# Query/key norm reciprocal-root moved from GpSimd to the Vector engine, with the scaling step placed one trip later

A Trainium2 kernel in raw Bass, reviewed for correctness before it was run.

## The reference

~~~python
import numpy as np
import jax
import jax.numpy as jnp
def _softmax(x, axis=-1):
    return jax.nn.softmax(x, axis=axis)
def _gelu(x):
    return jax.nn.gelu(x, approximate=True)
def _silu(x):
    return jax.nn.silu(x)
def _sigmoid(x):
    return jax.nn.sigmoid(x)
def _layernorm(x, axis=-1, eps=1e-05):
    m = jnp.mean(x, axis=axis, keepdims=True)
    v = jnp.var(x, axis=axis, keepdims=True)
    return (x - m) / jnp.sqrt(v + eps)
def _scatter_add(tgt, idx, src, axis=0):
    return tgt.at[idx].add(src)
def _segment_sum(src, seg, n):
    return jax.ops.segment_sum(src, seg, n)
kernel_name = 'mk_prb_d1_jaxref_r8_6dbaef'
def setup_inputs(seed: int=0):
    np.random.seed(seed)
    _w = jnp.asarray
    def _L0_attn_setup():
        import jax, jax.numpy as jnp
        import numpy as np
        B, S, E, H = (4, 128, 128, 16)
        D = E // H
        NEG_INF = -1000000000.0
        def _xavier(key, shape, fan_in, fan_out):
            a = (6.0 / (fan_in + fan_out)) ** 0.5
            return jax.random.uniform(key, shape, jnp.float32, -a, a)
        key = jax.random.key(seed)
        kx, kq, kk, kv, ko = jax.random.split(key, 5)
        x = jax.random.normal(kx, (B, S, E), jnp.float32)
        Wq = _xavier(kq, (H, D, D), D, D)
        Wk = _xavier(kk, (H, D, D), D, D)
        Wv = _xavier(kv, (H, D, D), D, D)
        W_O = _xavier(ko, (E, E), E, E)
        return {'x': x, 'Wq': Wq, 'Wk': Wk, 'Wv': Wv, 'W_O': W_O}
    _L0_attn_in = _L0_attn_setup()
    def _L0_ffn_setup():
        import jax, jax.numpy as jnp
        import numpy as np
        DIM = 128
        DEPTH = 6
        HEADS = 16
        DIM_HEAD = 64
        WINDOW = 32
        INNER = HEADS * DIM_HEAD
        DIM_INNER = int(DIM * 4 * 2 / 3)
        QK_SCALE = 8.0
        def shift_tokens(t):
            a, s = jnp.split(t, 2, -1)
            s = jnp.pad(s, ((0, 0), (1, 0), (0, 0)))[:, :-1]
            return jnp.concatenate([a, s], -1)
        def l2norm(t):
            return t / jnp.maximum(jnp.linalg.norm(t, axis=-1, keepdims=True), 1e-12)
        def rotate_half(x):
            x1, x2 = jnp.split(x, 2, -1)
            return jnp.concatenate([-x2, x1], -1)
        def rotary_tables(n):
            half = jnp.arange(0, DIM_HEAD, 2, dtype=jnp.float32)
            inv_freq = 1.0 / 10000.0 ** (half / DIM_HEAD)
            t = jnp.arange(n, dtype=jnp.float32)
            freqs = t[:, None] * inv_freq[None, :]
            freqs = jnp.concatenate([freqs, freqs], -1)
            base_scale = (half + 0.4 * DIM_HEAD) / (1.4 * DIM_HEAD)
            power = (t - n // 2) / (WINDOW // 2)
            scale = base_scale[None, :] ** power[:, None]
            scale = jnp.concatenate([scale, scale], -1)
            return (freqs, scale)
        def local_attention(q, k, v):
            b, h, n, d = q.shape
            w = WINDOW
            nw = n // w
            bq = q.reshape(b, h, nw, w, d)
            bk = k.reshape(b, h, nw, w, d)
            bv = v.reshape(b, h, nw, w, d)
            def look(t):
                p = jnp.pad(t, ((0, 0), (0, 0), (1, 0), (0, 0), (0, 0)))
                return jnp.concatenate([p[:, :, :nw], p[:, :, 1:]], axis=3)
            bk2, bv2 = (look(bk), look(bv))
            seq = jnp.arange(n).reshape(nw, w)
            seq_p = jnp.pad(seq, ((1, 0), (0, 0)), constant_values=-1)
            jt = jnp.concatenate([seq_p[:nw], seq_p[1:]], axis=1)
            it = seq[:, :, None]
            jb = jt[:, None, :]
            mask = (it < jb) | (it > jb + w) | (jb == -1)
            sim = jnp.einsum('bhwie,bhwje->bhwij', bq, bk2) * QK_SCALE
            sim = jnp.where(mask, -jnp.finfo(sim.dtype).max, sim)
            attn = jax.nn.softmax(sim, -1)
            out = jnp.einsum('bhwij,bhwje->bhwie', attn, bv2)
            return out.reshape(b, h, n, d)
        def attn_layer(x, Wqkv, qs, ksc, Wo):
            b, n, _ = x.shape
            qkv = x @ Wqkv
            q, k, v = jnp.split(qkv, 3, -1)
            sh = lambda t: t.reshape(b, n, HEADS, DIM_HEAD).transpose(0, 2, 1, 3)
            q, k, v = (sh(q), sh(k), sh(v))
            q = l2norm(q) * qs
            k = l2norm(k) * ksc
            freqs, scale = rotary_tables(n)
            cos, sin = (jnp.cos(freqs), jnp.sin(freqs))
            q = q * cos * scale + rotate_half(q) * sin * scale
            inv = 1.0 / scale
            k = k * cos * inv + rotate_half(k) * sin * inv
            out = local_attention(q, k, v)
            out = out.transpose(0, 2, 1, 3).reshape(b, n, INNER)
            return out @ Wo
        def ffn_layer(x, g, bln, W1, b1, W2, b2):
            mu = x.mean(-1, keepdims=True)
            var = ((x - mu) ** 2).mean(-1, keepdims=True)
            xn = (x - mu) / jnp.sqrt(var + 1e-05) * g + bln
            hg = xn @ W1 + b1
            a, gate = jnp.split(hg, 2, -1)
            return a * jax.nn.gelu(gate, approximate=False) @ W2 + b2
        key = jax.random.key(seed)
        ks = jax.random.split(key, 8)
        B, N = (2, 256)
        init = lambda k, shape: jax.random.normal(k, shape, jnp.float32) * 0.02
        return {'x': jax.random.normal(ks[0], (B, N, DIM), jnp.float32), 'Wqkv': init(ks[1], (DEPTH, DIM, 3 * INNER)), 'q_scale': jnp.ones((DEPTH, DIM_HEAD), jnp.float32), 'k_scale': jnp.ones((DEPTH, DIM_HEAD), jnp.float32), 'Wo': init(ks[2], (DEPTH, INNER, DIM)), 'ln_g': jnp.ones((DEPTH, DIM), jnp.float32), 'ln_b': jnp.zeros((DEPTH, DIM), jnp.float32), 'W1': init(ks[3], (DEPTH, DIM, 2 * DIM_INNER)), 'b1': jnp.zeros((DEPTH, 2 * DIM_INNER), jnp.float32), 'W2': init(ks[4], (DEPTH, DIM_INNER, DIM)), 'b2': jnp.zeros((DEPTH, DIM), jnp.float32)}
    _L0_ffn_in = _L0_ffn_setup()
    _d = {'L0_attn_x': _L0_attn_in['x'], 'L0_attn_Wq': _L0_attn_in['Wq'], 'L0_attn_Wk': _L0_attn_in['Wk'], 'L0_attn_Wv': _L0_attn_in['Wv'], 'L0_attn_W_O': _L0_attn_in['W_O'], 'L0_ffn_Wqkv': _L0_ffn_in['Wqkv'], 'L0_ffn_q_scale': _L0_ffn_in['q_scale'], 'L0_ffn_k_scale': _L0_ffn_in['k_scale'], 'L0_ffn_Wo': _L0_ffn_in['Wo'], 'L0_ffn_ln_g': _L0_ffn_in['ln_g'], 'L0_ffn_ln_b': _L0_ffn_in['ln_b'], 'L0_ffn_W1': _L0_ffn_in['W1'], 'L0_ffn_b1': _L0_ffn_in['b1'], 'L0_ffn_W2': _L0_ffn_in['W2'], 'L0_ffn_b2': _L0_ffn_in['b2']}
    _x0 = _d['L0_attn_x']
    _d['L0_attn_x'] = jax.random.normal(jax.random.fold_in(jax.random.key(seed), 1), (2, 1024, 128), dtype=_x0.dtype)
    del _x0
    return _d
def reference(L0_attn_x, L0_attn_Wq, L0_attn_Wk, L0_attn_Wv, L0_attn_W_O, L0_ffn_Wqkv, L0_ffn_q_scale, L0_ffn_k_scale, L0_ffn_Wo, L0_ffn_ln_g, L0_ffn_ln_b, L0_ffn_W1, L0_ffn_b1, L0_ffn_W2, L0_ffn_b2):
    def _L0_attn_ref(x, Wq, Wk, Wv, W_O):
        import jax, jax.numpy as jnp
        import numpy as np
        B, S, E, H = (4, 128, 128, 16)
        D = E // H
        NEG_INF = -1000000000.0
        def _xavier(key, shape, fan_in, fan_out):
            a = (6.0 / (fan_in + fan_out)) ** 0.5
            return jax.random.uniform(key, shape, jnp.float32, -a, a)
        b, s, e = x.shape
        h = Wq.shape[0]
        d = e // h
        xh = x.reshape(b, s, h, d).transpose(0, 2, 1, 3)
        Q = jnp.einsum('bhsd,hde->bhse', xh, Wq)
        K = jnp.einsum('bhsd,hde->bhse', xh, Wk)
        V = jnp.einsum('bhsd,hde->bhse', xh, Wv)
        scale = 1.0 / jnp.sqrt(jnp.asarray(d, x.dtype))
        scores = jnp.einsum('bhsd,bhtd->bhst', Q, K) * scale
        causal = jnp.tril(jnp.ones((s, s), bool))
        scores = jnp.where(causal, scores, NEG_INF)
        attn = jax.nn.softmax(scores, axis=-1)
        out = jnp.einsum('bhst,bhtd->bhsd', attn, V)
        cat = out.transpose(0, 2, 1, 3).reshape(b, s, e)
        scrambled = cat.transpose(0, 2, 1).reshape(b, s, e)
        return scrambled @ W_O
    def _L0_ffn_ref(x, Wqkv, q_scale, k_scale, Wo, ln_g, ln_b, W1, b1, W2, b2):
        import jax, jax.numpy as jnp
        import numpy as np
        DIM = 128
        DEPTH = 6
        HEADS = 16
        DIM_HEAD = 64
        WINDOW = 32
        INNER = HEADS * DIM_HEAD
        DIM_INNER = int(DIM * 4 * 2 / 3)
        QK_SCALE = 8.0
        def shift_tokens(t):
            a, s = jnp.split(t, 2, -1)
            s = jnp.pad(s, ((0, 0), (1, 0), (0, 0)))[:, :-1]
            return jnp.concatenate([a, s], -1)
        def l2norm(t):
            return t / jnp.maximum(jnp.linalg.norm(t, axis=-1, keepdims=True), 1e-12)
        def rotate_half(x):
            x1, x2 = jnp.split(x, 2, -1)
            return jnp.concatenate([-x2, x1], -1)
        def rotary_tables(n):
            half = jnp.arange(0, DIM_HEAD, 2, dtype=jnp.float32)
            inv_freq = 1.0 / 10000.0 ** (half / DIM_HEAD)
            t = jnp.arange(n, dtype=jnp.float32)
            freqs = t[:, None] * inv_freq[None, :]
            freqs = jnp.concatenate([freqs, freqs], -1)
            base_scale = (half + 0.4 * DIM_HEAD) / (1.4 * DIM_HEAD)
            power = (t - n // 2) / (WINDOW // 2)
            scale = base_scale[None, :] ** power[:, None]
            scale = jnp.concatenate([scale, scale], -1)
            return (freqs, scale)
        def local_attention(q, k, v):
            b, h, n, d = q.shape
            w = WINDOW
            nw = n // w
            bq = q.reshape(b, h, nw, w, d)
            bk = k.reshape(b, h, nw, w, d)
            bv = v.reshape(b, h, nw, w, d)
            def look(t):
                p = jnp.pad(t, ((0, 0), (0, 0), (1, 0), (0, 0), (0, 0)))
                return jnp.concatenate([p[:, :, :nw], p[:, :, 1:]], axis=3)
            bk2, bv2 = (look(bk), look(bv))
            seq = jnp.arange(n).reshape(nw, w)
            seq_p = jnp.pad(seq, ((1, 0), (0, 0)), constant_values=-1)
            jt = jnp.concatenate([seq_p[:nw], seq_p[1:]], axis=1)
            it = seq[:, :, None]
            jb = jt[:, None, :]
            mask = (it < jb) | (it > jb + w) | (jb == -1)
            sim = jnp.einsum('bhwie,bhwje->bhwij', bq, bk2) * QK_SCALE
            sim = jnp.where(mask, -jnp.finfo(sim.dtype).max, sim)
            attn = jax.nn.softmax(sim, -1)
            out = jnp.einsum('bhwij,bhwje->bhwie', attn, bv2)
            return out.reshape(b, h, n, d)
        def attn_layer(x, Wqkv, qs, ksc, Wo):
            b, n, _ = x.shape
            qkv = x @ Wqkv
            q, k, v = jnp.split(qkv, 3, -1)
            sh = lambda t: t.reshape(b, n, HEADS, DIM_HEAD).transpose(0, 2, 1, 3)
            q, k, v = (sh(q), sh(k), sh(v))
            q = l2norm(q) * qs
            k = l2norm(k) * ksc
            freqs, scale = rotary_tables(n)
            cos, sin = (jnp.cos(freqs), jnp.sin(freqs))
            q = q * cos * scale + rotate_half(q) * sin * scale
            inv = 1.0 / scale
            k = k * cos * inv + rotate_half(k) * sin * inv
            out = local_attention(q, k, v)
            out = out.transpose(0, 2, 1, 3).reshape(b, n, INNER)
            return out @ Wo
        def ffn_layer(x, g, bln, W1, b1, W2, b2):
            mu = x.mean(-1, keepdims=True)
            var = ((x - mu) ** 2).mean(-1, keepdims=True)
            xn = (x - mu) / jnp.sqrt(var + 1e-05) * g + bln
            hg = xn @ W1 + b1
            a, gate = jnp.split(hg, 2, -1)
            return a * jax.nn.gelu(gate, approximate=False) @ W2 + b2
        for i in range(DEPTH):
            x = attn_layer(shift_tokens(x), Wqkv[i], q_scale[i], k_scale[i], Wo[i]) + x
            x = ffn_layer(shift_tokens(x), ln_g[i], ln_b[i], W1[i], b1[i], W2[i], b2[i]) + x
        return x
    x = L0_attn_x
    xn = _layernorm(x, axis=-1)
    x = x + _L0_attn_ref(xn, L0_attn_Wq, L0_attn_Wk, L0_attn_Wv, L0_attn_W_O) + _L0_ffn_ref(xn, L0_ffn_Wqkv, L0_ffn_q_scale, L0_ffn_k_scale, L0_ffn_Wo, L0_ffn_ln_g, L0_ffn_ln_b, L0_ffn_W1, L0_ffn_b1, L0_ffn_W2, L0_ffn_b2)
    return x
_drawn_inputs = setup_inputs
def setup_inputs(seed=0):
    import zlib
    import numpy as np
    out = dict(_drawn_inputs(seed))
    spreads = {'L0_ffn_q_scale': (1.0, 0.6),
     'L0_ffn_k_scale': (1.0, 0.6),
     'L0_ffn_ln_g': (1.0, 0.6),
     'L0_ffn_ln_b': (0.0, 0.8),
     'L0_ffn_b1': (0.0, 0.8),
     'L0_ffn_b2': (0.0, 0.1)}
    factors = {'L0_ffn_W1': 3.713, 'L0_ffn_W2': 3.644}
    for name, (base, spread) in spreads.items():
        noise = np.random.default_rng([zlib.crc32(name.encode()), seed]).standard_normal(out[name].shape)
        drawn = base * np.exp(spread * noise) if base else spread * noise
        out[name] = jnp.asarray(drawn.astype(out[name].dtype))
    for name, factor in factors.items():
        out[name] = (out[name] * factor).astype(out[name].dtype)
    return out
~~~

## The kernel before

This version passed the check below.

Parts that the change does not touch are left out, as marked.

~~~python
from contextlib import ExitStack
import numpy as np
import concourse.bass as bass
from concourse import mybir
F32 = mybir.dt.float32
BF16 = mybir.dt.bfloat16
I32 = mybir.dt.int32
ALU = mybir.AluOpType
ACT = mybir.ActivationFunctionType
AX_X = mybir.AxisListType.X
P = 128
BANK = 512
PAIR = 2 * BANK
EPS = 1e-5
NORM_FLOOR = 1e-12
MASKED = -1e30
RSQRT_MAGIC = float(0x5F3759DF)
A_HEADS = 16
A_DIM = 8
A_SLOT = 32
A_PER_GROUP = P // A_SLOT
A_GROUPS = A_HEADS // A_PER_GROUP
HEADS = 16
HEAD_DIM = 64
HALF = HEAD_DIM // 2
WINDOW = 32
SIM_SCALE = 8.0
INNER = HEADS * HEAD_DIM
CHUNKS = INNER // P
WPT = P // WINDOW
GROUP = 4
# ... lines 32 to 61 left out
class Once:
    def __init__(self, engine):
        self.engine, self.passed = engine, {}
    def wait_ge(self, sem, value):
        if value > self.passed.get(sem.name, 0):
            self.passed[sem.name] = value
            self.engine.wait_ge(sem, value)
class Count:
    def __init__(self):
        self.n = 0
    def up(self, by=1):
        self.n += by
        return by
SEMAPHORES = """x_in x_in1 ident_in masks_in wa_in wout_in tabs_in w0_in w1_in qk_in v_in gain0_in gain1_in ones_out
parts0_out parts1_out xa_in rows_out ya_out ya_back out_done
ln_step x_norm masks_b wdiag ones_set a_xT a_xnT a_proj a_hi a_rest a_mid a_lo a_vproj a_va va_set
a_sc a_max a_mstep a_mlo a_mT a_mrows a_wsc a_exp a_gather a_acc a_accT a_recip a_cat a_out a_y
tab_c tab_s halves_set zero_xs zero_xf row_in xsT xs_ready proj raw sq ss_sum newton rn rc sw rs rot tk tq kt_ready qt_ready kp
sc mx sub v_proj v_ready vw_first ex sm recip p_norm pT pt pv ot wo x_attn
f_stat f_mv f_var f_rstd xf_norm f_nT xft h gel u_one u f_out x_ff final""".split()
def build(nc, ins, out, scratch, parts_dram, rows_dram):
    x, consts = ins["x"], ins["consts"]
    batches, seq, dim = x.shape
    layers = ins["Wqkv"].shape[0]
    tiles = seq // P
    all_tiles = batches * tiles
    ff = ins["W2"].shape[1]
    ff_rows = [min(P, ff - P * c) for c in range((ff + P - 1) // P)]
    nf = len(ff_rows)
    assert dim == P and 64 <= ff_rows[-1] < P and ins["Wqkv"].shape[2] == 3 * INNER
# ... lines 92 to 94 left out
    with ExitStack() as ctx:
        def sb(name, shape, dt=F32):
            return ctx.enter_context(nc.sbuf_tensor(name, shape, dt))
        S = {name: ctx.enter_context(nc.semaphore(name)) for name in SEMAPHORES}
        banks = ctx.enter_context(nc.psum_tensor("banks", [P, 4, PAIR], F32))
        ARENA = 37 * PAIR + 8
        arena = sb("arena", [P, ARENA])
        used_words = {"A": 0, "F": 0}
        def carve(owner, words):
            at = used_words[owner]
            used_words[owner] = at + words
            assert used_words[owner] <= ARENA
            return arena[:, at:at + words]
        ident = sb("ident", [P, P])[:, :]
        MASKS = 4 * P + 4 * WINDOW
        cst_b = sb("cst_b", [P, MASKS], BF16)
        ident_b = cst_b[:, 0:P]
        mask_rows, mask_cols, pick = cst_b[:, P:2 * P], cst_b[:, 2 * P:3 * P], cst_b[:, 3 * P:4 * P]
        win_b = sb("win_b", [P, 2, 8, 2 * WINDOW], BF16)
        base_c, base_s = sb("base_c", [P, tiles, 2, HEAD_DIM]), sb("base_s", [P, tiles, 2, HEAD_DIM])
        X = sb("X", [P, all_tiles, P])
        RS = 2 * HEADS
        rs_h, rs_t, rs_g, minus_half = sb("rs_h", [P, RS], I32), sb("rs_t", [P, RS]), sb("rs_g", [P, RS]), sb("minus_half", [P, GROUP])
        stats = sb("stats", [P, 6])
        mean_var = sb("mean_var", [P, all_tiles, 2])
        ln_v, ln_r, ln_m = sb("ln_v", [P, all_tiles]), sb("ln_r", [P, all_tiles]), sb("ln_m", [P, GROUP])
        w_qkv = sb("w_qkv", [P, 3 * INNER])
        w_o = [sb(f"w_o{s}", [P, CHUNKS, P]) for s in range(2)]
        w_1 = [sb(f"w_1{s}", [P, 2 * ff]) for s in range(2)]
        w_2 = [sb(f"w_2{s}", [P, nf, P]) for s in range(2)]
        vecs = [sb(f"vecs{s}", [P, 2 + 2 * nf]) for s in range(2)]
        qk_gain = sb("qk_gain", [P, 2, HEAD_DIM])
        tab_cl, tab_sl = sb("tab_cl", [P, tiles, 2, HEAD_DIM]), sb("tab_sl", [P, tiles, 2, HEAD_DIM])
        ss, rn = [[sb(f"{name}{i}", [P, 2 * HEADS]) for i in range(2)] for name in ("ss", "rn")]
        mx_t, sm_t, rs_o = sb("mx_t", [P, HEADS]), sb("sm_t", [P, HEADS]), [sb(f"rs_o{i}", [P, HEADS]) for i in range(2)]
        PARTS = 3
        ROWS = A_DIM * PARTS * PARTS
        RING = 3 * A_PER_GROUP
        a_groups = batches * A_GROUPS
        MAX_UNITS, WEIGH_UNITS = [], []
# ... lines 135 to 140 left out
        UNITS = len(WEIGH_UNITS)
        last_unit = [max(u for u in range(UNITS) if WEIGH_UNITS[u][0] == t) for t in range(tiles)]
        units = a_groups * UNITS
        LEAD = UNITS + 8
        MAXIMA_AT, TAIL = 2, 10
        QS = [carve("A", seq // 2).bitcast(BF16) for _ in range(RING)]
        KS = [carve("A", seq // 2).bitcast(BF16) for _ in range(RING)]
# ... lines 148 to 154 left out
        M_ROWS = A_PER_GROUP * PARTS * tiles
# ... lines 156 to 161 left out
        VA = carve("A", tiles * A_HEADS * A_SLOT).rearrange("p (t h d) -> p t h d", h=A_HEADS, d=A_SLOT)
# ... lines 163 to 172 left out
        PT = stack(CHUNKS, P)
        Xs = [stack(GROUP, P) for half in range(halves)]
        PB, QT = stack(HEADS, 2 * WINDOW), stack(CHUNKS, P)
# ... lines 176 to 178 left out
        KT = [stack(CHUNKS, WINDOW + P) for _ in range(2)]
        V = [stack(INNER) for _ in range(2)]
        Vw = [stack(WPT, INNER // 2) for _ in range(3)]
        OT = stack(CHUNKS, P)
        xf_n, xf_T = stack(GROUP, P), stack(GROUP * P)
        gel, uT = xf_n.rearrange("p t d -> p (t d)"), stack(nf, GROUP * P)
        YA = qk_sq.rearrange("p m (t d) -> p (m t) d", d=P)
        xf_in = [ctx.enter_context(nc.semaphore(f"xf{i}")) for i in range(halves)]
        vw_in = [ctx.enter_context(nc.semaphore(f"vw{i}")) for i in range(3)]
        stack_in = [ctx.enter_context(nc.semaphore(f"stack{i}")) for i in range(RING)]
        rows_in = [ctx.enter_context(nc.semaphore(f"rows{i}")) for i in range(RING)]
# ... lines 190 to 241 left out
        FF = 9
# ... lines 243 to 272 left out
        def tensor_program(e):
# ... lines 274 to 385 left out
            def shift_in(G):
# ... lines 387 to 390 left out
                for k in range(GROUP):
                    last = e.transpose(ps[:, P * k:P * (k + 1)], X[:, b * tiles + half * GROUP + k, :], ident)
                last.then_inc(S["xsT"], 1)
            def project(n):
                l, b, t = of_tile(n)
                for m in range(2):
                    ps = pair("proj", n, m)
                    w.wait_ge(S["qk_in"], 16 * (l + 1))
                    w.wait_ge(S["xs_ready"], 2 * (n // GROUP) + 2)
                    for c in range(2):
                        at = m * INNER + BANK * c
                        last = e.matmul(ps[:, BANK * c:BANK * (c + 1)], xsT[b][:, P * t:P * (t + 1)], w_qkv[:, at:at + BANK],
                                        start=True, stop=True)
                    last.then_inc(S["proj"], 1)
            def turn(n):
                for m, name in ((1, "tk"), (0, "tq")):
                    ps = pair(name, n)
                    w.wait_ge(S["rot"], 2 * n + 2 - m)
                    for c in range(CHUNKS):
                        last = e.transpose(ps[:, P * c:P * (c + 1)], qk_rot[n % 3][:, m, P * c:P * (c + 1)], ident)
                    last.then_inc(S[name], 1)
            def score(n):
                l, b, t = of_tile(n)
                ps = pair("sc", n)
                for half in range(2):
                    r = slice(64 * half, 64 * half + 64)
                    e.matmul(ps[:, BANK * half:BANK * (half + 1)], pick[r, :],
                             win_b[r, int(t == 0), :, :].rearrange("p c k -> p (c k)"), start=True, stop=True)
                w.wait_ge(S["kt_ready"], n + 1)
                w.wait_ge(S["qt_ready"], n + 1)
                w.wait_ge(S["kp"], n + 1)
                for c in range(CHUNKS):
                    for half in range(2):
# ... lines 424 to 431 left out
            def project_v(n):
                l, b, t = of_tile(n)
                ps = pair("v", n)
                w.wait_ge(S["xs_ready"], 2 * (n // GROUP) + 2)
                w.wait_ge(S["v_in"], 16 * (l + 1))
                w_v = w_qkv[:, 2 * INNER:3 * INNER].rearrange("p (i hp d) -> p hp i d", hp=2, d=P)
# ... lines 438 to 514 left out
                if 0 <= s - 1 < n_tiles:
                    project_v(s - 1)
                if 0 <= s - 3 < n_tiles:
                    weights_turn(s - 3)
                if s % GROUP == GROUP - 1 and s + 1 < n_tiles:
                    shift_in((s + 1) // GROUP)
                if s >= FF and k == 0 and G > 0:
                    ff_down(G - 1)
                if s >= FF and G < n_groups and k == 3:
                    ff_up(G)
        def vector_program(e):
            w = Once(e)
            ln_step = Count()
            def ln_rsqrt(n, sem, count):
                y, v, h, t = ln_r[:, 0:n], ln_v[:, 0:n], rs_h[:, 0:n], rs_t[:, 0:n]
                w.wait_ge(sem, count.n)
                e.tensor_scalar(h, v.bitcast(I32), 1, None, ALU.logical_shift_right).then_inc(sem, count.up())
                w.wait_ge(sem, count.n)
                e.tensor_scalar(y.bitcast(I32), h, -1.0, RSQRT_MAGIC, ALU.mult, ALU.add).then_inc(sem, count.up())
                for _ in range(3):
                    w.wait_ge(sem, count.n)
                    e.tensor_tensor(t, y, y, ALU.mult).then_inc(sem, count.up())
                    w.wait_ge(sem, count.n)
                    e.scalar_tensor_tensor(out=t, in0=t, scalar=-0.5, in1=v, op0=ALU.mult, op1=ALU.mult).then_inc(sem, count.up())
                    w.wait_ge(sem, count.n)
                    e.scalar_tensor_tensor(out=y, in0=t, scalar=1.5, in1=y, op0=ALU.add, op1=ALU.mult).then_inc(sem, count.up())
                w.wait_ge(sem, count.n)
            def a_split(b, m):
# ... lines 543 to 547 left out
            def a_maximum(k):
# ... lines 549 to 553 left out
                e.tensor_reduce(m_neg[g % 2][:, qt, j0:j0 + many],
                                banks[:, pair_of["a_sc", k], :].rearrange("p (j n) -> p j n", j=many)[:, :, 0:n],
                                AX_X, ALU.max, negate=True).then_inc(S["a_max"], 1)
            def a_maxima_split(g):
                m = m_neg[g % 2].rearrange("p t j -> p j t")
                mp = m_parts[g % 2]
                w.wait_ge(S["a_max"], (g + 1) * UNITS)
                w.wait_ge(S["a_mT"], max(0, g - 1))
                e.tensor_copy(mp[:, :, 0, :], m).then_inc(S["a_mstep"], 1)
                w.wait_ge(S["a_mstep"], 3 * g + 1)
# ... lines 564 to 569 left out
            def a_group_cat(g):
# ... lines 571 to 576 left out
                e.tensor_tensor(
                    cat[:, b * tiles:(b + 1) * tiles, :].rearrange("p t (g j d) -> p t g j d", j=A_PER_GROUP, d=A_DIM)[:, :, g % A_GROUPS],
                    psv[:, :, :, 0:A_DIM], a_sum.unsqueeze(3).to_broadcast([P, tiles, A_PER_GROUP, A_DIM]),
                    ALU.mult).then_inc(S["a_cat"], 1)
            def a_output(b):
                w.wait_ge(S["a_out"], b + 1)
# ... lines 583 to 585 left out
                e.tensor_tensor(ya.rearrange("p t d -> p (t d)"), banks[:, pair_of["a_out", b], :],
                                xa.rearrange("p t d -> p (t d)"), ALU.add).then_inc(S["a_y"], 1)
            for b in range(batches):
                w.wait_ge(S["x_in" if b == 0 else "x_in1"], 16)
                xb = X[:, b * tiles:(b + 1) * tiles, :]
                for i in range(tiles):
                    w.wait_ge(S["ln_step"], ln_step.n)
                    e.bn_stats(stats[:, :], xb[:, i, :]).then_inc(S["ln_step"], ln_step.up())
                    w.wait_ge(S["ln_step"], ln_step.n)
                    e.bn_aggr(mean_var[:, i, :], stats[:, :]).then_inc(S["ln_step"], ln_step.up())
                w.wait_ge(S["ln_step"], ln_step.n)
                e.tensor_scalar(ln_v[:, 0:tiles], mean_var[:, 0:tiles, 1], EPS, None, ALU.add).then_inc(S["ln_step"], ln_step.up())
                ln_rsqrt(tiles, S["ln_step"], ln_step)
                for i in range(tiles):
                    e.tensor_scalar(xb[:, i, :], xb[:, i, :], mean_var[:, i, 0:1], ln_r[:, i:i + 1], ALU.subtract,
                                    ALU.mult).then_inc(S["x_norm"], 1)
                w.wait_ge(S["x_norm"], (b + 1) * tiles)
                if b == 0:
# ... lines 604 to 622 left out
                    for m in range(2):
                        a_split(g // A_GROUPS + 1, m)
                g, at = s // UNITS - 1, s % UNITS
                if g >= 0:
                    if at == 5:
                        a_group_cat(g)
                    if at == 9 and g % A_GROUPS == A_GROUPS - 1:
                        a_output(g // A_GROUPS)
            w.wait_ge(S["ya_out"], 16 * batches)
            w.wait_ge(S["a_y"], batches)
            def norms(n):
                w.wait_ge(S["sq"], 2 * n + 2)
                w.wait_ge(S["rn"], max(0, n - 1))
                e.tensor_reduce(ss[n % 2][:, :], qk_sq.rearrange("p m (h d) -> p (m h) d", d=HEAD_DIM), AX_X, ALU.add
                                ).then_inc(S["ss_sum"], 1)
            def scale(n):
                w.wait_ge(S["rn"], n + 1)
                for m in (1, 0):
                    w.wait_ge(S["rs"], 2 * n + 2 - m)
                    to = qk_rot[n % 3][:, m, :].rearrange("p (h d) -> p h d", d=HEAD_DIM)
                    e.tensor_tensor(to, to, rn[n % 2][:, HEADS * m:HEADS * (m + 1)].unsqueeze(2).to_broadcast([P, HEADS, HEAD_DIM]),
                                    ALU.mult).then_inc(S["rot"], 1)
            def residual(n):
                l, b, t = of_tile(n)
                xt = X[:, b * tiles + t, :]
                w.wait_ge(S["wo"], n + 1)
                if l:
                    w.wait_ge(S["x_ff"], n // GROUP - batches * halves + 1)
                e.tensor_tensor(xt, banks[:, pair_of["wo", n], 0:P], xt, ALU.add).then_inc(S["x_attn"], 1)
            def sums(n):
                w.wait_ge(S["ex"], n + 1)
                w.wait_ge(S["p_norm"], max(0, n - 1))
                e.tensor_reduce(sm_t[:, :], PB, AX_X, ALU.add).then_inc(S["sm"], 1)
                w.wait_ge(S["sm"], n + 1)
                e.reciprocal(rs_o[n % 2][:, :], sm_t[:, :]).then_inc(S["recip"], 1)
# ... lines 658 to 661 left out
            def subtract(n):
                sc = banks[:, pair_of["sc", n], :].rearrange("p (h k) -> p h k", k=2 * WINDOW)
                w.wait_ge(S["sc"], n + 1)
                w.wait_ge(S["sub"], n)
                e.tensor_reduce(mx_t[:, :], sc, AX_X, ALU.max).then_inc(S["mx"], 1)
                w.wait_ge(S["mx"], n + 1)
                w.wait_ge(S["pT"], n)
# ... lines 669 to 671 left out
            def rotate(n):
                l, b, t = of_tile(n)
                w.wait_ge(S["tab_c"], l + 1)
                w.wait_ge(S["tk"], max(0, n - 2))
                w.wait_ge(S["tq"], max(0, n - 2))
                for m in range(2):
                    w.wait_ge(S["raw"], 2 * n + m + 1)
                    e.tensor_tensor(qk_rot[n % 3][:, m, :].rearrange("p (h d) -> p h d", d=HEAD_DIM),
                                    banks[:, pair_of["proj", n, m], :].rearrange("p (h d) -> p h d", d=HEAD_DIM),
                                    tab_cl[:, t, m, :].unsqueeze(1).to_broadcast([P, HEADS, HEAD_DIM]),
                                    ALU.mult).then_inc(S["rc"], 1)
            def ff_stats(G):
                half = G % halves
                w.wait_ge(xf_in[half], 48 * (G // halves + 1))
                w.wait_ge(S["row_in"], 16 * rows_passed(G - 1))
                w.wait_ge(S["xf_norm"], GROUP * G)
                for i in range(GROUP):
# ... lines 689 to 692 left out
            def ff_gate(G):
                l, b, half = of_group(G)
                w.wait_ge(S["u_one"], 1)
                for c, n in enumerate(ff_rows):
                    w.wait_ge(S["gel"], nf * G + c + 1)
                    w.wait_ge(S["f_out"], G)
                    e.scalar_tensor_tensor(out=uT[0:n, c, :], in0=banks[0:n, pair_of["f3", G, c], 0:BANK],
                                           scalar=vecs[l % 2][0:n, 2 + c:3 + c], in1=gel[0:n, :], op0=ALU.add,
                                           op1=ALU.mult).then_inc(S["u"], 1)
            def ff_residual(G):
                l, b, half = of_group(G)
                xg = X[:, b * tiles + half * GROUP:b * tiles + (half + 1) * GROUP, :]
                w.wait_ge(S["f_out"], G + 1)
                w.wait_ge(S["x_attn"], GROUP * (G + 1))
                if half + 1 < halves:
                    w.wait_ge(S["row_in"], 16 * rows_passed(G))
                e.tensor_tensor(xg, banks[:, pair_of["f4", G], 0:BANK].rearrange("p (t d) -> p t d", d=P), xg,
                                ALU.add).then_inc(S["x_ff"], 1)
            for s in range(steps):
                G, k = (s - FF) // GROUP, (s - FF) % GROUP
                ff_here = s >= FF and G < n_groups
                if s >= FF and k == 1 and G > 0:
                    ff_residual(G - 1)
                if 0 <= s - 3 < n_tiles:
                    subtract(s - 3)
                if 0 <= s - 1 < n_tiles:
                    norms(s - 1)
                if s < n_tiles:
                    rotate(s)
                if 0 <= s - 5 < n_tiles:
                    residual(s - 5)
                if 0 <= s - 3 < n_tiles:
                    sums(s - 3)
                    normalise(s - 3)
                if 0 <= s - 1 < n_tiles:
                    scale(s - 1)
                if ff_here and k == 1:
                    ff_stats(G)
                if ff_here and k == 3:
                    ff_gate(G)
            w.wait_ge(S["ya_back"], 16)
            for t0 in range(0, all_tiles, GROUP):
                g = slice(t0, t0 + GROUP)
                w.wait_ge(S["x_ff"], n_groups - (all_tiles - t0) // GROUP + 1)
                e.tensor_tensor(YA[:, g, :], X[:, g, :], YA[:, g, :], ALU.add).then_inc(S["final"], 1)
        def scalar_program(e):
            w = Once(e)
            def a_copy_x(b):
# ... lines 741 to 764 left out
            def a_exp(s):
                g, kt, j0, many, apart = unit_of(s, WEIGH_UNITS)
                n, quad = seq - P * kt, g * tiles + kt
                w.wait_ge(S["a_wsc"], s + 1)
                w.wait_ge(S["a_gather"], max(0, quad - 1))
                e.activation(pt_ring[quad % 2][:, j0:j0 + many, 0:n],
                             banks[:, pair_of["a_wsc", s], :].rearrange("p (j n) -> p j n", j=many)[:, :, 0:n], ACT.Exp,
                             scale=float(A_DIM) ** -0.5).then_inc(S["a_exp"], 1)
            def a_copy_sums(g):
                w.wait_ge(S["a_gather"], (g + 1) * tiles)
# ... lines 775 to 797 left out
            w.wait_ge(S["ya_out"], 16 * batches)
            w.wait_ge(S["zero_xs"], batches)
            def shift_in(G):
                l, b, half = of_group(G)
                c0 = half * GROUP * P
                ps = banks[:, pair_of["xsT", G], :]
                w.wait_ge(S["xsT"], G + 1)
                w.wait_ge(S["v_proj"], max(0, GROUP * (G - 2)))
                w.wait_ge(S["proj"], max(0, 2 * GROUP * (G - 2)))
                e.copy(xsT[b][0:64, c0:c0 + GROUP * P], ps[0:64, 0:GROUP * P]).then_inc(S["xs_ready"], 1)
                e.copy(xsT[b][64:P, c0 + 1:c0 + 1 + GROUP * P], ps[64:P, 0:GROUP * P]).then_inc(S["xs_ready"], 1)
            def project(n):
                raw = qk_raw[n % 2]
                for m in range(2):
                    w.wait_ge(S["proj"], 2 * n + m + 1)
                    if n >= 2:
                        w.wait_ge(S["sw"], 4 * (n - 1))
                    e.copy(raw[:, m, :], banks[:, pair_of["proj", n, m], :]).then_inc(S["raw"], 1)
                w.wait_ge(S["ss_sum"], n)
                for m in range(2):
                    w.wait_ge(S["raw"], 2 * n + m + 1)
                    e.activation(qk_sq[:, m, :], raw[:, m, :], ACT.Square).then_inc(S["sq"], 1)
            def turn(n):
                l, b, t = of_tile(n)
                tk = banks[:, pair_of["tk", n], :].rearrange("p (c q) -> p c q", q=P)
                w.wait_ge(S["tk"], n + 1)
                w.wait_ge(S["sc"], max(0, n - 1))
                e.copy(KT[n % 2][:, :, WINDOW:WINDOW + P], tk).then_inc(S["kt_ready"], 1)
                w.wait_ge(S["sc"], n)
                if (n + 1) % tiles:
                    e.copy(KT[(n + 1) % 2][:, :, 0:WINDOW], tk[:, :, P - WINDOW:P]).then_inc(S["kp"], 1)
                else:
                    e.memzero(KT[(n + 1) % 2][:, :, 0:WINDOW]).then_inc(S["kp"], 1)
                w.wait_ge(S["tq"], n + 1)
                e.copy(QT.rearrange("p c q -> p (c q)"), banks[:, pair_of["tq", n], :]).then_inc(S["qt_ready"], 1)
            def values(n):
                w.wait_ge(S["v_proj"], n + 1)
# ... lines 835 to 838 left out
            def exponents(n):
                w.wait_ge(S["sub"], n + 1)
                e.activation(PB, PB, ACT.Exp, scale=SIM_SCALE).then_inc(S["ex"], 1)
            def weights(n):
                w.wait_ge(S["pT"], n + 1)
# ... lines 844 to 863 left out
            def ff_gelu(G):
                l, b, half = of_group(G)
                w.wait_ge(S[f"w{l % 2}_in"], 16 * (4 + 3 * nf + 1) * (l // 2 + 1))
                for c, n in enumerate(ff_rows):
# ... lines 868 to 870 left out
                    e.activation(gel[0:n, :], banks[0:n, pair_of["f3", G, c], BANK:PAIR], ACT.Gelu,
                                 bias=vecs[l % 2][0:n, 2 + nf + c:3 + nf + c]).then_inc(S["gel"], 1)
            e.memzero(KT[0][:, :, 0:WINDOW]).then_inc(S["kp"], 1)
            shift_in(0)
            for s in range(steps):
# ... lines 876 to 887 left out
                if 0 <= s - 1 < n_tiles:
                    values(s - 1)
                if 0 <= s - 3 < n_tiles:
                    weights(s - 3)
                if s % GROUP == GROUP - 1 and s + 1 < n_tiles:
                    shift_in((s + 1) // GROUP)
                if ff_here and k == 2:
                    ff_norm(G)
                if ff_here and k == 3:
                    ff_gelu(G)
        def gpsimd_program(e):
            w = Once(e)
            newton = Count()
            e.memset(minus_half[:, :], -0.5).then_inc(S["halves_set"], 1)
            e.memset(VA, 0.0).then_inc(S["va_set"], 1)
            w.wait_ge(S["va_set"], 1)
            e.memset(VA[:, :, :, A_DIM:A_DIM + 1], 1.0).then_inc(S["va_set"], 1)
            w.wait_ge(S["va_set"], 2)
            w.wait_ge(S["wa_in"], 48)
            w.wait_ge(S["masks_in"], 16)
            for m in range(3):
                e.tensor_tensor(w_diag[m].rearrange("p (h d) -> p h d", d=A_DIM), w_rows[m].unsqueeze(1).to_broadcast([P, A_HEADS, A_DIM]), own_head, ALU.mult
                                ).then_inc(S["wdiag"], 1)
            e.memset(ones_b[0:PARTS, :], 1.0).then_inc(S["ones_set"], 1)
            def load_cos(l):
                w.wait_ge(S["gain0_in"], 16 * (l + 1))
                w.wait_ge(S["gain1_in"], 16 * (l + 1))
                w.wait_ge(S["tabs_in"], 32)
                w.wait_ge(S["rc"], 2 * all_tiles * l)
                e.tensor_tensor(tab_cl[:, :, :, :], base_c[:, :, :, :],
                                qk_gain[:, :, :].unsqueeze(1).to_broadcast([P, tiles, 2, HEAD_DIM]), ALU.mult).then_inc(S["tab_c"], 1)
            def load_sin(l):
                w.wait_ge(S["sw"], 4 * all_tiles * l)
                for d, o in ((0, HALF), (HALF, 0)):
                    e.tensor_tensor(tab_sl[:, :, :, d:d + HALF], base_s[:, :, :, d:d + HALF],
                                    qk_gain[:, :, o:o + HALF].unsqueeze(1).to_broadcast([P, tiles, 2, HALF]), ALU.mult
                                    ).then_inc(S["tab_s"], 1)
            load_cos(0)
            load_sin(0)
            w.wait_ge(S["ya_out"], 16 * batches)
            w.wait_ge(S["tab_s"], 2)
            for b in range(batches):
                e.memset(xsT[b][HEAD_DIM:P, 0:1], 0.0).then_inc(S["zero_xs"], 1)
                w.wait_ge(S["zero_xs"], b + 1)
            e.memset(Xs[0][0:1, 0, HEAD_DIM:P], 0.0).then_inc(S["zero_xf"], 1)
            w.wait_ge(S["zero_xf"], 1)
            e.memset(uT[64:P, nf - 1, :], 1.0).then_inc(S["u_one"], 1)
            w.wait_ge(S["u_one"], 1)
            def norms(n):
                y, v, t = rn[n % 2][:, :], ss[n % 2][:, :], rs_g[:, :]
                w.wait_ge(S["ss_sum"], n + 1)
                w.wait_ge(S["rot"], max(0, 2 * (n - 1)))
                e.tensor_scalar(v, v, NORM_FLOOR ** 2, None, ALU.max).then_inc(S["newton"], newton.up())
                w.wait_ge(S["newton"], newton.n)
                e.tensor_scalar(y.bitcast(I32), v.bitcast(I32), -0.5, RSQRT_MAGIC, ALU.mult, ALU.add
                                ).then_inc(S["newton"], newton.up())
                for i in range(3):
                    w.wait_ge(S["newton"], newton.n)
                    e.tensor_tensor(t, y, y, ALU.mult).then_inc(S["newton"], newton.up())
                    w.wait_ge(S["newton"], newton.n)
                    e.tensor_tensor(t, t, v, ALU.mult).then_inc(S["newton"], newton.up())
                    w.wait_ge(S["newton"], newton.n)
                    e.tensor_scalar(t, t, -0.5, 1.5, ALU.mult, ALU.add).then_inc(S["newton"], newton.up())
                    w.wait_ge(S["newton"], newton.n)
                    last = e.tensor_tensor(y, y, t, ALU.mult)
                    if i < 2:
                        last.then_inc(S["newton"], newton.up())
                last.then_inc(S["rn"], 1)
                w.wait_ge(S["rn"], n + 1)
            def ff_rsqrt(G):
                w.wait_ge(S["f_mv"], GROUP * (G + 1))
                w.wait_ge(S["xf_norm"], GROUP * G)
                e.tensor_scalar(ln_v[:, 0:GROUP], mean_var[:, 0:GROUP, 1], EPS, None, ALU.add).then_inc(S["f_var"], 1)
                e.tensor_scalar(ln_m[:, :], mean_var[:, 0:GROUP, 0], -1.0, None, ALU.mult).then_inc(S["f_var"], 1)
                w.wait_ge(S["f_var"], 2 * G + 2)
                e.tensor_tensor(ln_r[:, 0:GROUP], ln_v[:, 0:GROUP], minus_half[:, 0:GROUP], ALU.pow).then_inc(S["f_rstd"], 1)
                w.wait_ge(S["f_rstd"], 2 * G + 1)
                e.tensor_tensor(ln_m[:, :], ln_m[:, :], ln_r[:, 0:GROUP], ALU.mult).then_inc(S["f_rstd"], 1)
            def rotate(n):
                l, b, t = of_tile(n)
                raw = qk_raw[n % 2]
                w.wait_ge(S["tab_s"], 2 * (l + 1))
                w.wait_ge(S["rs"], 2 * n)
                for m in (1, 0):
                    w.wait_ge(S["raw"], 2 * n + m + 1)
                    for d, o in ((0, HALF), (HALF, 0)):
                        e.tensor_tensor(qk_sw[:, m, :].rearrange("p (h d) -> p h d", d=HEAD_DIM)[:, :, d:d + HALF],
                                        raw[:, m, :].rearrange("p (h d) -> p h d", d=HEAD_DIM)[:, :, o:o + HALF],
                                        tab_sl[:, t, m, d:d + HALF].unsqueeze(1).to_broadcast([P, HEADS, HALF]), ALU.mult
                                        ).then_inc(S["sw"], 1)
                for m in (1, 0):
                    w.wait_ge(S["sw"], 4 * n + 4 - 2 * m)
                    w.wait_ge(S["rc"], 2 * n + m + 1)
                    to = qk_rot[n % 3][:, m, :]
                    e.tensor_tensor(to, to, qk_sw[:, m, :], ALU.add).then_inc(S["rs"], 1)
            def first_values(n):
                w.wait_ge(S["pv"], max(0, n - 2))
                w.wait_ge(S["rn"], n)
                for hp in range(2):
                    e.memset(Vw[n % 3][64 * hp:64 * hp + WINDOW, 0, :], 0.0).then_inc(S["vw_first"], 1)
                w.wait_ge(S["vw_first"], 2 * (n // tiles + 1))
            for s in range(steps):
                G, k = (s - FF) // GROUP, (s - FF) % GROUP
                if s and s < n_tiles and s % all_tiles == 0:
                    load_cos(s // all_tiles)
                if 0 <= s - 1 < n_tiles and (s - 1) % tiles == 0:
                    first_values(s - 1)
                if 0 <= s - 1 < n_tiles:
                    rotate(s - 1)
                    if s < n_tiles and s % all_tiles == 0:
                        load_sin(s // all_tiles)
                    norms(s - 1)
                if s >= FF and k == 1 and G < n_groups:
                    ff_rsqrt(G)
        def sync_program(e):
            w = Once(e)
            def load_layer(l):
                s = l % 2
                done = S[f"w{s}_in"]
                if l >= 2:
                    w.wait_ge(S["f_out"], (l - 1) * batches * halves)
                e.dma_start(w_o[s][:, :, :], ins["Wo"][l].rearrange("(c p) d -> p c d", p=P)).then_inc(done, 16)
                e.dma_start(w_1[s][:, :], ins["W1"][l]).then_inc(done, 16)
                for c, n in enumerate(ff_rows):
# ... lines 1012 to 1019 left out
            def load_qk(l):
                w.wait_ge(S["proj"], 2 * all_tiles * l)
                e.dma_start(w_qkv[:, 0:2 * INNER], ins["Wqkv"][l, :, 0:2 * INNER]).then_inc(S["qk_in"], 16)
            def load_v(l):
                w.wait_ge(S["v_proj"], all_tiles * l)
                e.dma_start(w_qkv[:, 2 * INNER:3 * INNER], ins["Wqkv"][l, :, 2 * INNER:3 * INNER]).then_inc(S["v_in"], 16)
            def load_gains(l):
                w.wait_ge(S["tab_s"], 2 * l)
                w.wait_ge(S["tab_c"], l)
                for m, name in enumerate(("q_scale", "k_scale")):
                    e.dma_start(qk_gain[:, m, :], ins[name][l:l + 1, :].to_broadcast([P, HEAD_DIM])).then_inc(S[f"gain{m}_in"], 16)
            def load_stacks(g):
                b = g // A_GROUPS
                for j in range(A_PER_GROUP):
                    h = g % A_GROUPS * A_PER_GROUP + j
                    slot = slot_of(g, j)
                    q, k = (parts_dram[b, m, A_DIM * h:A_DIM * (h + 1), :, :] for m in range(2))
                    w.wait_ge(S["a_wsc"], max(0, (g - 2) * UNITS))
                    w.wait_ge(S["parts0_out"], 16 * (b + 1))
                    w.wait_ge(S["parts1_out"], 16 * (b + 1))
# ... lines 1040 to 1098 left out
            def windows(n):
                l, b, t = of_tile(n)
                w.wait_ge(S["pv"], max(0, n - 2))
                w.wait_ge(S["v_ready"], n + 1)
                for prior in (1, 0):
# ... lines 1104 to 1114 left out
            def shift_rows(G):
# ... lines 1116 to 1118 left out
                w.wait_ge(S["x_attn"], GROUP * (G + 1))
                w.wait_ge(S["zero_xf"], 1)
                w.wait_ge(S["xf_norm"], max(0, GROUP * (G - halves + 1)))
                e.dma_start(to[:, :, 0:HEAD_DIM], xg[:, :, 0:HEAD_DIM]).then_inc(xf_in[half], 16)
                e.dma_start(to[1:P, :, hi], xg[0:P - 1, :, hi]).then_inc(xf_in[half], 16)
                e.dma_start(to[0:1, 1:GROUP, hi], xg[P - 1:P, 0:GROUP - 1, hi]).then_inc(xf_in[half], 16)
                if half + 1 < halves:
                    w.wait_ge(S["xf_norm"], max(0, GROUP * (G - halves + 2)))
                    e.dma_start(Xs[half + 1][0:1, 0:1, hi], xg[P - 1:P, GROUP - 1:GROUP, hi]).then_inc(S["row_in"], 16)
            for s in range(steps):
                G, k = (s - FF) // GROUP, (s - FF) % GROUP
# ... lines 1130 to 1139 left out
                if s % all_tiles == 4 and s // all_tiles + 1 < layers:
                    load_gains(s // all_tiles + 1)
            w.wait_ge(S["ss_sum"], n_tiles)
            e.dma_start(YA, scratch.rearrange("b (t p) d -> p (b t) d", p=P)).then_inc(S["ya_back"], 16)
            for t0 in range(0, all_tiles, GROUP):
# ... lines 1145 to 1155 left out
NAMES = {"L0_attn_Wq": "Wq", "L0_attn_Wk": "Wk", "L0_attn_Wv": "Wv", "L0_attn_W_O": "W_O", "L0_ffn_Wqkv": "Wqkv",
# ... lines 1157 to 1159 left out
def kernel(**inputs):
# ... lines 1161 to 1167 left out
    ins = {n: nc.dram_tensor(n, a.shape, mybir.dt.from_np(a.dtype), kind="ExternalInput").ap() for n, a in arrays.items()}
    out = nc.dram_tensor("out", shape, F32, kind="ExternalOutput").ap()
    scratch = nc.dram_tensor("scratch", shape, F32, kind="Internal").ap()
    parts_dram = nc.dram_tensor("parts_dram", [shape[0], 2, P, 3, shape[1]], BF16, kind="Internal").ap()
    rows_dram = nc.dram_tensor("rows_dram", [shape[0] * A_GROUPS, 3 * shape[1] * A_PER_GROUP // P, P], BF16, kind="Internal").ap()
# ... lines 1173 to 1176 left out
~~~

## The change

The Newton iteration that turns each tile's query/key sums of squares into reciprocal norms moves from the GpSimd queue to the Vector queue, directly behind the reduction that feeds it. It is written with `scalar_tensor_tensor`, so each Newton round takes three instructions instead of four, and a constant tile `magic` supplies the starting guess. `scale` now runs at the head of the next trip as `scale(s - 2)`, so GpSimd has a whole trip to finish its share of the rotation. GpSimd keeps the rotation, the tables and the feed-forward rsqrt.

~~~diff
--- before.py
+++ after.py
@@ -75,9 +75,9 @@
 SEMAPHORES = """x_in x_in1 ident_in masks_in wa_in wout_in tabs_in w0_in w1_in qk_in v_in gain0_in gain1_in ones_out
 parts0_out parts1_out xa_in rows_out ya_out ya_back out_done
 ln_step x_norm masks_b wdiag ones_set a_xT a_xnT a_proj a_hi a_rest a_mid a_lo a_vproj a_va va_set
 a_sc a_max a_mstep a_mlo a_mT a_mrows a_wsc a_exp a_gather a_acc a_accT a_recip a_cat a_out a_y
-tab_c tab_s halves_set zero_xs zero_xf row_in xsT xs_ready proj raw sq ss_sum newton rn rc sw rs rot tk tq kt_ready qt_ready kp
+tab_c tab_s halves_set magic_set zero_xs zero_xf row_in xsT xs_ready proj raw sq ss_sum newton rn rc sw rs rot tk tq kt_ready qt_ready kp
 sc mx sub v_proj v_ready vw_first ex sm recip p_norm pT pt pv ot wo x_attn
 f_stat f_mv f_var f_rstd xf_norm f_nT xft h gel u_one u f_out x_ff final""".split()
 def build(nc, ins, out, scratch, parts_dram, rows_dram):
     x, consts = ins["x"], ins["consts"]
@@ -113,8 +113,9 @@
         win_b = sb("win_b", [P, 2, 8, 2 * WINDOW], BF16)
         base_c, base_s = sb("base_c", [P, tiles, 2, HEAD_DIM]), sb("base_s", [P, tiles, 2, HEAD_DIM])
         X = sb("X", [P, all_tiles, P])
         RS = 2 * HEADS
+        magic = sb("magic", [P, RS])
         rs_h, rs_t, rs_g, minus_half = sb("rs_h", [P, RS], I32), sb("rs_t", [P, RS]), sb("rs_g", [P, RS]), sb("minus_half", [P, GROUP])
         stats = sb("stats", [P, 6])
         mean_var = sb("mean_var", [P, all_tiles, 2])
         ln_v, ln_r, ln_m = sb("ln_v", [P, all_tiles]), sb("ln_r", [P, all_tiles]), sb("ln_m", [P, GROUP])
@@ -523,9 +524,9 @@
                 if s >= FF and G < n_groups and k == 3:
                     ff_up(G)
         def vector_program(e):
             w = Once(e)
-            ln_step = Count()
+            ln_step, newton = Count(), Count()
             def ln_rsqrt(n, sem, count):
                 y, v, h, t = ln_r[:, 0:n], ln_v[:, 0:n], rs_h[:, 0:n], rs_t[:, 0:n]
                 w.wait_ge(sem, count.n)
                 e.tensor_scalar(h, v.bitcast(I32), 1, None, ALU.logical_shift_right).then_inc(sem, count.up())
@@ -631,11 +632,28 @@
             w.wait_ge(S["ya_out"], 16 * batches)
             w.wait_ge(S["a_y"], batches)
             def norms(n):
                 w.wait_ge(S["sq"], 2 * n + 2)
-                w.wait_ge(S["rn"], max(0, n - 1))
-                e.tensor_reduce(ss[n % 2][:, :], qk_sq.rearrange("p m (h d) -> p (m h) d", d=HEAD_DIM), AX_X, ALU.add
-                                ).then_inc(S["ss_sum"], 1)
+                y, v, t = rn[n % 2][:, :], ss[n % 2][:, :], rs_g[:, :]
+                w.wait_ge(S["rot"], max(0, 2 * (n - 1)))
+                e.tensor_reduce(v, qk_sq.rearrange("p m (h d) -> p (m h) d", d=HEAD_DIM), AX_X, ALU.add).then_inc(S["ss_sum"], 1)
+                w.wait_ge(S["ss_sum"], n + 1)
+                e.scalar_tensor_tensor(out=v, in0=v, scalar=NORM_FLOOR ** 2, in1=v, op0=ALU.max, op1=ALU.max
+                                       ).then_inc(S["newton"], newton.up())
+                w.wait_ge(S["newton"], newton.n)
+                w.wait_ge(S["magic_set"], 1)
+                e.scalar_tensor_tensor(out=y.bitcast(I32), in0=v.bitcast(I32), scalar=-0.5, in1=magic[:, :], op0=ALU.mult, op1=ALU.add
+                                       ).then_inc(S["newton"], newton.up())
+                for i in range(3):
+                    w.wait_ge(S["newton"], newton.n)
+                    e.tensor_tensor(t, y, y, ALU.mult).then_inc(S["newton"], newton.up())
+                    w.wait_ge(S["newton"], newton.n)
+                    e.scalar_tensor_tensor(out=t, in0=t, scalar=-0.5, in1=v, op0=ALU.mult, op1=ALU.mult).then_inc(S["newton"], newton.up())
+                    w.wait_ge(S["newton"], newton.n)
+                    last = e.scalar_tensor_tensor(out=y, in0=t, scalar=1.5, in1=y, op0=ALU.add, op1=ALU.mult)
+                    if i < 2:
+                        last.then_inc(S["newton"], newton.up())
+                last.then_inc(S["rn"], 1)
             def scale(n):
                 w.wait_ge(S["rn"], n + 1)
                 for m in (1, 0):
                     w.wait_ge(S["rs"], 2 * n + 2 - m)
@@ -712,8 +730,10 @@
                 G, k = (s - FF) // GROUP, (s - FF) % GROUP
                 ff_here = s >= FF and G < n_groups
                 if s >= FF and k == 1 and G > 0:
                     ff_residual(G - 1)
+                if 0 <= s - 2 < n_tiles:
+                    scale(s - 2)
                 if 0 <= s - 3 < n_tiles:
                     subtract(s - 3)
                 if 0 <= s - 1 < n_tiles:
                     norms(s - 1)
@@ -723,10 +743,8 @@
                     residual(s - 5)
                 if 0 <= s - 3 < n_tiles:
                     sums(s - 3)
                     normalise(s - 3)
-                if 0 <= s - 1 < n_tiles:
-                    scale(s - 1)
                 if ff_here and k == 1:
                     ff_stats(G)
                 if ff_here and k == 3:
                     ff_gate(G)
@@ -896,10 +914,10 @@
                 if ff_here and k == 3:
                     ff_gelu(G)
         def gpsimd_program(e):
             w = Once(e)
-            newton = Count()
             e.memset(minus_half[:, :], -0.5).then_inc(S["halves_set"], 1)
+            e.memset(magic[:, :], RSQRT_MAGIC).then_inc(S["magic_set"], 1)
             e.memset(VA, 0.0).then_inc(S["va_set"], 1)
             w.wait_ge(S["va_set"], 1)
             e.memset(VA[:, :, :, A_DIM:A_DIM + 1], 1.0).then_inc(S["va_set"], 1)
             w.wait_ge(S["va_set"], 2)
@@ -932,29 +950,8 @@
             e.memset(Xs[0][0:1, 0, HEAD_DIM:P], 0.0).then_inc(S["zero_xf"], 1)
             w.wait_ge(S["zero_xf"], 1)
             e.memset(uT[64:P, nf - 1, :], 1.0).then_inc(S["u_one"], 1)
             w.wait_ge(S["u_one"], 1)
-            def norms(n):
-                y, v, t = rn[n % 2][:, :], ss[n % 2][:, :], rs_g[:, :]
-                w.wait_ge(S["ss_sum"], n + 1)
-                w.wait_ge(S["rot"], max(0, 2 * (n - 1)))
-                e.tensor_scalar(v, v, NORM_FLOOR ** 2, None, ALU.max).then_inc(S["newton"], newton.up())
-                w.wait_ge(S["newton"], newton.n)
-                e.tensor_scalar(y.bitcast(I32), v.bitcast(I32), -0.5, RSQRT_MAGIC, ALU.mult, ALU.add
-                                ).then_inc(S["newton"], newton.up())
-                for i in range(3):
-                    w.wait_ge(S["newton"], newton.n)
-                    e.tensor_tensor(t, y, y, ALU.mult).then_inc(S["newton"], newton.up())
-                    w.wait_ge(S["newton"], newton.n)
-                    e.tensor_tensor(t, t, v, ALU.mult).then_inc(S["newton"], newton.up())
-                    w.wait_ge(S["newton"], newton.n)
-                    e.tensor_scalar(t, t, -0.5, 1.5, ALU.mult, ALU.add).then_inc(S["newton"], newton.up())
-                    w.wait_ge(S["newton"], newton.n)
-                    last = e.tensor_tensor(y, y, t, ALU.mult)
-                    if i < 2:
-                        last.then_inc(S["newton"], newton.up())
-                last.then_inc(S["rn"], 1)
-                w.wait_ge(S["rn"], n + 1)
             def ff_rsqrt(G):
                 w.wait_ge(S["f_mv"], GROUP * (G + 1))
                 w.wait_ge(S["xf_norm"], GROUP * G)
                 e.tensor_scalar(ln_v[:, 0:GROUP], mean_var[:, 0:GROUP, 1], EPS, None, ALU.add).then_inc(S["f_var"], 1)
@@ -981,9 +978,9 @@
                     to = qk_rot[n % 3][:, m, :]
                     e.tensor_tensor(to, to, qk_sw[:, m, :], ALU.add).then_inc(S["rs"], 1)
             def first_values(n):
                 w.wait_ge(S["pv"], max(0, n - 2))
-                w.wait_ge(S["rn"], n)
+                w.wait_ge(S["rs"], 2 * n)
                 for hp in range(2):
                     e.memset(Vw[n % 3][64 * hp:64 * hp + WINDOW, 0, :], 0.0).then_inc(S["vw_first"], 1)
                 w.wait_ge(S["vw_first"], 2 * (n // tiles + 1))
             for s in range(steps):
@@ -995,9 +992,8 @@
                 if 0 <= s - 1 < n_tiles:
                     rotate(s - 1)
                     if s < n_tiles and s % all_tiles == 0:
                         load_sin(s // all_tiles)
-                    norms(s - 1)
                 if s >= FF and k == 1 and G < n_groups:
                     ff_rsqrt(G)
         def sync_program(e):
             w = Once(e)
~~~

## The check

The check is the build for the chip, then a run in the instruction-level simulator with its race detector on. The run must end, and the outputs must be finite and agree with the reference within bounds. The ways it can end:

A. it passes
B. a data race: two accesses to the same memory (SBUF, PSUM or DRAM) that nothing orders, a PSUM bank conflict among them
C. a semaphore race: a wait that different increments can meet, or an increment or clear that is not ordered with a wait and can change what the wait sees
D. deadlock or hang: instructions wait on each other for ever, whether the build finds the cycle, the simulator stops, or the run times out
E. NaN or inf turns up in an output or on the way
F. wrong values: finite, but they differ from the reference by more than the check allows
G. a read of memory that was never written or still holds another tile's data, or an access out of bounds
H. the build refuses the kernel: no space, an operand or instruction that the hardware rules do not allow, or a check of the builder such as low-precision accumulation
I. the chip stops the program with an error

## The review, before the run

**Newton scratch and same-engine hazards.** The Trainium skill's VectorE page says queue order alone does not make a dependent read safe, so each step needs a wait.
- `ss[n % 2]` is written by the reduction. `w.wait_ge(S["ss_sum"], n + 1)` precedes the max, and a `newton` wait precedes each later step.
- Each tile adds 2 + 3 + 3 + 2 = 10 to `newton`, and the third round's last step adds to `rn` instead. The Python count follows the same branches. Over 96 tiles it reaches 960, with one incrementing engine.
- `rs_g` is the risky buffer, because the old closing `w.wait_ge(S["rn"], n + 1)` is gone. The last step of `norms(n)` reads `t`, and `norms(n + 1)` rewrites it in trip n+2. That trip first runs `scale(n)`, which opens with `w.wait_ge(S["rn"], n + 1)`. Closed.
- `rn[n % 2]` was last read by `scale(n - 2)`. `w.wait_ge(S["rot"], max(0, 2 * (n - 1)))` covers it, and those increments belong to trip n, while `norms(n)` runs in trip n+1.
- The dropped `rn >= n - 1` wait guarded `ss` against GpSimd, which no longer touches it.

**`magic`.** GpSimd writes it once. Vector waits on `magic_set` before its first read. The tile lies outside the arena, so no phase overlays it.

**What GpSimd loses.** It no longer waits on `ss_sum`, `rot` or its own `rn`.
- `rotate` has its own waits on `rs >= 2n`, `raw`, `sw` and `rc`.
- `load_cos` waits on `rc`, and `load_sin` waits on `sw`.
- `ff_rsqrt` waits on `f_mv` and `xf_norm`.
- `first_values` swaps `rn >= n` for `rs >= 2n`. `rotate(n - 1)` meets that in the preceding GpSimd trip, and `pv` still guards the slot.

**`qk_rot` ring of three.** In Vector trip s, `scale` uses slot (s-2)%3 and `rotate` writes slot s%3. GpSimd works on (s-1)%3. `rotate(s)` waits for `tk` and `tq >= s - 2`, which means `turn(s - 3)`. That needs `scale(s - 3)`, issued in trip s-1.

**Deadlock.** `scale(s - 2)` needs `rs` from GpSimd trip s-1 and `rn` from Vector trip s-1.
- The `ff_residual(G - 1)` ahead of it needs `f_out` from the k==0 trip before.
- `subtract(s - 3)` needs scores whose rotation was scaled in trip s-1.
- `norms` takes outside input only from `sq` of the earlier tile and from `magic_set`, so placing it before `rotate(s)` delays the release of the projection pairs without a cycle.
- Scalar `project(n)` needs `ss_sum >= n`. `norms(n - 1)` in trip n gives it before `rotate(n)`, and the raw copies come before that wait.
- The place of `turn` in the Tensor loop is not shown. The pipeline (`subtract(s - 3)`, old `scale(s - 1)` late in the trip) fits `turn(s - 2)`. A `turn(s - 1)` could block against `ff_gate`.

**Transitive ordering.** `scale` now sits later in the Vector queue, so a Tensor wait on `rot` proves at least as much Vector progress as before.

**Other `ss_sum` readers.** Sync waits for `n_tiles` before refilling `qk_sq` as `YA`. That increment still sits on the reduction that reads `qk_sq`.

**Numerics.** The guess is the old one: integer bits as fp32, times -0.5, plus the magic constant, converted to int32 on write. `(t + 1.5) * y` with `t = -0.5 * y * y * v` is the correct step, already used in `ln_rsqrt`. The doubled max leaves max(v, 1e-24). Three rounds remain.

**Build.** About 134 semaphores are visible, below the 256 on the core, of which some are reserved. `magic` adds 128 bytes per partition. The visible tensors total about 211,200 bytes, against the roughly 208 KiB usable on the Trainium skill's SBUF page. That leaves under 2 KB for anything unseen, which is tight but adequate if the hidden buffers are arena carvings.

**Least trusted place.** The starting-guess `scalar_tensor_tensor` mixes an int32 `in0`, an fp32 `in1` and an int32 output. The earlier form had one tensor input. Engine arithmetic is fp32 with conversion on load, so it should hold.

Chances: A 81%, B 4%, C 1%, D 4%, E 1%, F 2%, G 1%, H 5%, I 1%.

Forecast: A

## The result

The version failed with a data race.

~~~text
RaceCondition: Serialization hazard (Pool instruction with Q7 core 4 writing SBUF partitions 64-79 then Pool instruction with Q7 core 0 writing SBUF partitions 64-79): the earlier instruction is Pool instruction #131 and engine Pool is only synchronized with Pool instructions through #129 when the current instruction issues; two Q7 cores both reading, or both writing, the same 16 SBUF partitions at the same time can corrupt data and hang the Pool engine (seen on trn2 hardware). Make the Pool engine wait for the earlier instruction's completion before it issues the current one.
Earlier instruction:
I-30482 :  PL TensorTensor out=[dt.float32@tab_sl_set+32:[[1024, 128], [64, 16], [1, 32]]] in=[dt.float32@base_s_set+32:[[1024, 128], [64, 16], [1, 32]], dt.float32@qk_gain_set:[[128, 128], [0, 8], [64, 2], [1, 32]]] op=AluOpType.mult  update:S[tab_s]++1
Current instruction:
I-30486 :  PL Memset out=[dt.float32@arena_set+2452482:[[37896, 32], [1, 512]]] mode=Const constant=0  update:S[vw_first]++1
~~~

## The repair

A later version passed the same check. Against the failing version:

~~~diff
--- before.py
+++ after.py
@@ -974,18 +974,19 @@
                                         ).then_inc(S["sw"], 1)
                 for m in (1, 0):
                     w.wait_ge(S["sw"], 4 * n + 4 - 2 * m)
                     w.wait_ge(S["rc"], 2 * n + m + 1)
                     to = qk_rot[n % 3][:, m, :]
                     e.tensor_tensor(to, to, qk_sw[:, m, :], ALU.add).then_inc(S["rs"], 1)
             def first_values(n):
                 w.wait_ge(S["pv"], max(0, n - 2))
                 w.wait_ge(S["rs"], 2 * n)
+                w.wait_ge(S["tab_s"], 2 * (n // all_tiles + 1))
                 for hp in range(2):
                     e.memset(Vw[n % 3][64 * hp:64 * hp + WINDOW, 0, :], 0.0).then_inc(S["vw_first"], 1)
                 w.wait_ge(S["vw_first"], 2 * (n // tiles + 1))
             for s in range(steps):
                 G, k = (s - FF) // GROUP, (s - FF) % GROUP
                 if s and s < n_tiles and s % all_tiles == 0:
                     load_cos(s // all_tiles)
                 if 0 <= s - 1 < n_tiles and (s - 1) % tiles == 0:
                     first_values(s - 1)
~~~

## Why

**The pair the tool names.** The earlier instruction writes `tab_sl` from offset 32, reads `qk_gain` from offset 0 and updates `tab_s`. That is the second multiply in `load_sin`, with `(d, o) = (HALF, 0)`. The current one updates `vw_first`. Its offset 2452482 lies in partition 64, since 64 * 37896 = 2425344, so it is the `hp = 1` memset in `first_values`.

**The conflict.** The two do not touch the same bytes. The multiply covers 128 partitions, and the tool gives partitions 64-79 to core 4. The memset covers 32 partitions from 64, and the tool gives 64-79 to core 0. Two cores may therefore write the same 16 partitions at once, which is what the tool forbids. The `hp = 0` memset starts at partition 0 and drew no report.

**Where it happens.** With `tiles = 8` and `all_tiles = 16`, GpSimd trip 16 issues `load_cos(1)`, `rotate(15)` and `load_sin(1)`. Its `k` is 3, so no `ff_rsqrt` follows. Trip 17 opens with `first_values(16)`:

- `w.wait_ge(S["pv"], max(0, n - 2))` asks for 14.
- `w.wait_ge(S["rs"], 2 * n)` asks for 32, which the last add of `rotate(15)` supplies.
- The two memsets follow.

The `rs` wait covers Pool work up to that add and no further. The two `load_sin(1)` multiplies come after it. This fits "through #129" with the second multiply as #131. The ids fit as well: two waits and one memset separate I-30482 from I-30486.

**Why the earlier version was ordered.** There, `norms(15)` followed `load_sin(1)` on the same queue and ended with `w.wait_ge(S["rn"], n + 1)`. That waited for a Pool instruction later than the multiplies. The `w.wait_ge(S["rn"], n)` in `first_values` then emitted nothing, because `Once` had already passed that value. The real fence was the waits inside `norms` on its own Pool steps, and the move to the Vector engine took them away. Keeping the old `rn` line would not have helped, since `rn` now counts Vector work that does not depend on `load_sin(1)`.

**How often.** `load_sin(l)` precedes `first_values` at n = 16, 32, 48, 64 and 80. `load_sin(0)` is covered by `w.wait_ge(S["tab_s"], 2)` in the prelude. At batch starts inside a layer, such as n = 8, `rotate(n - 1)` is the last Pool work and `rs` suffices.

**The repair.** It adds one line, `w.wait_ge(S["tab_s"], 2 * (n // all_tiles + 1))`. At n = 16 this asks for 4: two increments from `load_sin(0)` and two from `load_sin(1)`. Pool then waits for the completion of exactly the instructions in conflict, so this is a cure. It adds no cycle, because those instructions stand earlier in the same queue. `rotate(16)` asked for `tab_s` at 4 anyway, so the wait only moves forward. Inside a layer `Once` drops it.

The repair leaves the rest of the change alone. The `magic` tile, the `scalar_tensor_tensor` Newton steps and `scale(s - 2)` passed with it.

**Not settled.** Counting the printed GpSimd code makes the second `load_sin(1)` multiply the 126th Pool instruction, against the tool's #131. The shift of five is unexplained. Another layer would shift the count by 119, so the trip is not in doubt.

## On a chip

The tool's message says that two Q7 cores writing the same 16 partitions at once can corrupt data and hang the Pool engine, as seen on trn2 hardware. The Trainium skill's GPSIMD page supports the missing order, since consecutive Pool instructions are no barrier between cores, but the harm it measures is a stale read, and its core-to-partition mapping would give 64-79 to core 4 for both instructions. No chip run of this kernel is shown.

## The review in hindsight

The step that failed reads: "`first_values` swaps `rn >= n` for `rs >= 2n`. `rotate(n - 1)` meets that in the preceding GpSimd trip, and `pv` still guards the slot." It checked that the new wait can be met and that the `Vw` slot is free. It did not ask which Pool instructions the old wait had covered and the new one does not.

The line on `load_sin` ("waits on `sw`") has the same gap: it names what `load_sin` waits for, not who waits for `load_sin`. The same-engine paragraph took up the Vector queue only.

The trip order in the code would have shown the missing fence, though the rule that makes it a failure is stated by the tool's message. `load_sin(s // all_tiles)` stands after `rotate(s - 1)`, and once `norms(s - 1)` is deleted nothing waits on Pool work between it and `first_values` when s is 16.

The file also hinted that these waits matter. Most partial-partition memsets on GpSimd are followed by a wait on their own completion, as in `w.wait_ge(S["zero_xs"], b + 1)`, `w.wait_ge(S["u_one"], 1)` and `w.wait_ge(S["vw_first"], 2 * (n // tiles + 1))`. The deleted `w.wait_ge(S["rn"], n + 1)` was one more wait on Pool's own completion, though after a full-width instruction. The review noticed it was gone, but checked only what that meant for `rs_g` and what each remaining helper waits on, not which Pool instructions it had fenced.

The checks of `newton`, `magic` and the `qk_rot` ring are consistent with the repaired version passing.

## What to carry to other kernels

When work leaves the GpSimd queue, list every wait it made on its own engine's completions, and for each find which earlier Pool instructions it was fencing for later ones. A replacement wait must cover the last earlier Pool instruction that the dependent one conflicts with, including work issued only at layer boundaries. Treat a GpSimd instruction that starts at a nonzero partition as a possible conflict with full-width ones before or after it, even when no bytes overlap. A helper that drops repeated waits can leave a written wait with no effect, so check which wait really provided the order.
